# A change to a kernel

A Trainium2 kernel in raw Bass. Each change is traced through the code before it is run; then its result is given, and at the end why.

## The inputs

From the reference program:

~~~python
kernel_name = 'mk_seq_postln_d2_jaxref_r8_2be78f'
~~~

The reference program's inputs, by name, type and shape:

~~~text
L0_attn_x: float32 [1, 1024, 512]
L0_attn_A_log: float32 [512, 16]
L0_attn_D: float32 [512]
L0_attn_x_proj_w: float32 [48, 512]
L0_attn_dt_proj_w: float32 [512, 16]
L0_attn_dt_proj_b: float32 [512]
L0_ffn_W_gate: float16 [1792, 512]
L0_ffn_W_up: float16 [1792, 512]
L0_ffn_W_down: float16 [512, 1792]
L1_attn_wq: float32 [512, 512]
L1_attn_wk: float32 [512, 512]
L1_attn_wv: float32 [512, 512]
L1_attn_wo: float32 [512, 512]
L1_ffn_gate_qweight: int32 [64, 1376]
L1_ffn_gate_scales: float16 [4, 1376]
L1_ffn_gate_zeros: int32 [4, 172]
L1_ffn_up_qweight: int32 [64, 1376]
L1_ffn_up_scales: float16 [4, 1376]
L1_ffn_up_zeros: int32 [4, 172]
L1_ffn_down_qweight: int32 [172, 512]
L1_ffn_down_scales: float16 [11, 512]
L1_ffn_down_zeros: int32 [11, 64]
~~~

## The kernel

This version passes the check below. Parts that the changes do not touch are left out, as marked.

~~~python
import concourse.bass as bass
from concourse import mybir
from contextlib import ExitStack
P = 128
T = 1024
TT = T // P
D = 512
DC = D // P
NS = 16
DTR = 16
F0 = 1792
M0 = F0 // P
F1 = 1376
M1 = (F1 + P - 1) // P
TAIL = F1 - (M1 - 1) * P
NH = 32
HD = D // NH
NP = NH // 2
GH = 4
NG = NH // GH
HALF = 512
EPS = 1e-5
WS = 256.0
# ... lines 24 to 29 stand in the diff
    def __init__(self, eng, sem):
        self.eng, self.sem, self.at = eng, sem, 0
    def done(self, ins):
        ins.then_inc(self.sem, 1)
        self.at = self.at + 1
        self.eng.wait_ge(self.sem, self.at)
    def loop(self, i, per):
        self.base = self.at
        self.at = self.base + i * per
    def end(self, passes, per):
        self.at = self.base + passes * per
def build(nc, x_fm, a_log, d_skip, xw, dtw, wg0, wu0, wd0, wq, wk, wv, wo,
          w1_q, w1_s, w1_z, ident, fold, mask, cos, sin, shifts, out):
    f32, f16, bf16, i32, u8 = mybir.dt.float32, mybir.dt.float16, mybir.dt.bfloat16, mybir.dt.int32, mybir.dt.uint8
# ... lines 44 to 46 left out
    ds = bass.ds
    ctx = ExitStack()
    with ctx:
        arena = ctx.enter_context(nc.sbuf_tensor("arena", [P, 200 * 256], f32))
        def view(kb, cols, dt):
            size = 4 if dt in (f32, i32) else 2
            a = int(kb * 256)
            return arena[:, a:a + cols * size // 4].bitcast(dt) if dt != f32 else arena[:, a:a + cols]
        def small(name, shape, dt=f32):
            return ctx.enter_context(nc.sbuf_tensor(name, shape, dt))
        def sem(name):
            return ctx.enter_context(nc.semaphore(name))
        ps = ctx.enter_context(nc.psum_tensor("ps", [P, 8, HALF], f32))
# ... lines 60 to 72 stand in the diff
        dt_in = view(146, T, f32)
        e_, log_e, small_e = view(150, T, f32), view(194, T, f32), view(198, T, f16)
        wg0_sb = view(158, DC * F0, f16).rearrange("p (c m) -> p c m", c=DC)
        wu0_sb = view(172, DC * F0, f16).rearrange("p (c m) -> p c m", c=DC)
        wd0_sb = view(186, M0 * D, f16).rearrange("p (m d) -> p m d", m=M0)
        xtok = view(16, TT * D, f32).rearrange("p (i d) -> p i d", i=TT)
        xh = view(32, DC * T, f16).rearrange("p (c t) -> p c t", c=DC)
        xl = view(40, DC * T, f16).rearrange("p (c t) -> p c t", c=DC)
        hh = view(48, M0 * T, f16).rearrange("p (m t) -> p m t", m=M0)
        hl = view(76, M0 * T, f16).rearrange("p (m t) -> p m t", m=M0)
        sg = view(104, 2 * T, f32).rearrange("p (b t) -> p b t", b=2)
        h32 = view(112, 2 * T, f32).rearrange("p (b t) -> p b t", b=2)
        wraw = view(0, 2 * DC * D, f32).rearrange("p (b c d) -> p b c d", b=2, c=DC)
        wsp = view(120, 4 * 2 * DC * D, f16).rearrange("p (w s c d) -> p w s c d", w=4, s=2, c=DC)
        ident_sb = small("ident_sb", [P, P])
        fold_sb = small("fold_sb", [P, 2 * NS])
        alog_sb = small("alog_sb", [P, DC, NS])
        negA = small("negA", [P, DC, NS])
        dskip_sb = small("dskip_sb", [P, DC])
        series_sb = small("series_sb", [P, 1])
        square_sb = small("square_sb", [P, 1])
        xw_sb = small("xw_sb", [P, DC, 2 * NS + DTR])
        dtw_sb = small("dtw_sb", [2 * NS + DTR + 1, D])
# ... lines 96 to 101 left out
        tok_stack = view(0, 2 * NH * 64, f16).rearrange("p (w h d) -> p w h d", w=2, h=NH)
        rot_a = view(188, 2 * D, f32).rearrange("p (w h d) -> p w h d", w=2, h=NH)
        rot_b = view(192, 2 * D, f32).rearrange("p (w h d) -> p w h d", w=2, h=NH)
        q_st = view(48, NP * T, f16).rearrange("p (r t) -> p r t", r=NP)
        k_st = view(80, NP * T, f16).rearrange("p (r t) -> p r t", r=NP)
# ... lines 107 to 109 left out
        v_ring = [view(kb, TT * GH * 32, f32).rearrange("p (i a d) -> p i a d", i=TT, a=GH) for kb in (172, 176)]
        k_pad = [view(kb, GH * T, f16).rearrange("p (a t) -> p a t", a=GH) for kb in (112, 120)]
# ... lines 112 to 129 left out
        ld_tab, tables_made = sem("ld_tab"), sem("tables_made")
        q_proj, k_proj, v_proj = sem("q_proj"), sem("k_proj"), sem("v_proj")
        roped, rope_summed, stack_high, stack_low, stacks_set = (
            sem("roped"), sem("rope_summed"), sem("stack_high"), sem("stack_low"), sem("stacks_set"))
        q_turned, k_turned, q_kept, k_kept, v_kept = (
            sem("q_turned"), sem("k_turned"), sem("q_kept"), sem("k_kept"), sem("v_kept"))
        pads_zeroed, v_ones = sem("pads_zeroed"), sem("v_ones")
        k_first = [sem(f"k_first{i}") for i in range(TT)]
        k_padded = [[sem(f"k_padded{slot}_{half}") for half in range(2)] for slot in range(2)]
        v_ringed, ring_full, ring_read = sem("v_ringed"), sem("ring_full"), sem("ring_read")
        m_joined, m_negated, m_rows, r_made = sem("m_joined"), sem("m_negated"), sem("m_rows"), sem("r_made")
        st_full, exp_done, pv_step, o_kept = sem("st_full"), sem("exp_done"), sem("pv_step"), sem("o_kept")
        o_turned, oh_done, ol_done = sem("o_turned"), sem("oh_done"), sem("ol_done")
# ... lines 143 to 186 left out
        def group_order(side):
# ... lines 188 to 200 left out
            while main or side:
# ... lines 202 to 211 left out
                if s <= m + SIDE_FIRST:
                    step = side.pop(0)
                    cols = sum(x[2] for x in SEARCH[step[2]][2]) if step[0] == "search" else 0
                    pe_at = s + (cols * col if cols else 0.45)
                    dve.append(max(dve[-1], pe_at) + (0.4 if step[0] == "out" else 0.0) + 0.07 + (cols or HALF) * 1.04e-3)
                else:
                    step, cost, after = main.pop(0)
                    pe_at = m + cost
                    if after:
                        act.append(max(act[-1], pe_at) + after)
                        exps_of[step[1]] = act[-1]
                        if step[1] == TT // 2 - 1:
                            padded = pe_at + 3.0
                        if step[:2] == ("keys", 0) and step[2][-1] == GH - 1:
                            act[-1] += 0.9
                            kept = act[-1] + 0.2
                order.append(step)
            return order
        NB = 2 * DC + DC
        w_words = [view(kb, NB * P, i32) for kb in (156, 162)]
        w_scales = [view(kb, NB * P, f16) for kb in (168, 171)]
        w_zeros = [view(kb, NB * P // PACK, i32) for kb in (174, 175)]
        w_nib = view(182, NB * P, i32)
        w_full = view(80, NB * P, f32)
        z_nib = view(196, NB * P // 2, f16).bitcast(u8)
        o_half = view(198, D, f16)
        gu = [view(kb, 2 * 2 * DC * P, f16).rearrange("p (s b n) -> p s b n", s=2, b=2 * DC) for kb in (56, 60)]
        wd1 = view(124, 2 * M1 * D, f16).rearrange("p (s m d) -> p s m d", s=2, m=M1)
        h1h = view(102, M1 * T, f16).rearrange("p (m t) -> p m t", m=M1)
        h1l = view(32, M1 * T, f16).rearrange("p (m t) -> p m t", m=M1)
        sg1 = view(0, 2 * T, f32).rearrange("p (b t) -> p b t", b=2)
        h132 = view(8, 2 * T, f32).rearrange("p (b t) -> p b t", b=2)
        shift_sb = small("shift_sb", [P, 1], i32)
        ld_shift = sem("ld_shift")
        ld_w1 = [sem("ld_w1_0"), sem("ld_w1_1")]
        w1_nib, w1_full, w1_scaled, w1_high, w1_low = (
            sem("w1_nib"), sem("w1_full"), sem("w1_scaled"), sem("w1_high"), sem("w1_low"))
        gate1_done, up1_done, silu1_done, h1_done, h1h_done, h1l_done = (
            sem("gate1_done"), sem("up1_done"), sem("silu1_done"), sem("h1_done"), sem("h1h_done"), sem("h1l_done"))
        out_stored = [sem("out_stored0"), sem("out_stored1")]
        ld_xw, ld_small, ld_w0 = sem("ld_xw"), sem("ld_small"), sem("ld_w0")
        ld_x = [sem(f"ld_x{c}") for c in range(DC)]
        ld_wraw = [sem(f"ld_wraw{w}") for w in range(4)]
# ... lines 255 to 261 stand in the diff
        ln_in, ln_taken, var_done, sdev_done, x_normed = sem("ln_in"), sem("ln_taken"), sem("var_done"), sem("sdev_done"), sem("x_normed")
        x_turned, xh_done, xl_done = sem("x_turned"), sem("xh_done"), sem("xl_done")
        gate_done, up_done, silu_done, h_done, hh_done, hl_done = (
            sem("gate_done"), sem("up_done"), sem("silu_done"), sem("h_done"), sem("hh_done"), sem("hl_done"))
        w_high, w_low = sem("w_high"), sem("w_low")
        dve_own, act_own = sem("dve_own"), sem("act_own")
        block = ctx.enter_context(nc.Block())
        @block.sync
        def _(sp):
            sp.dma_start(xw_sb[:], xw.rearrange("(c p) r -> p c r", p=P)).then_inc(ld_xw, 16)
            for c in range(DC):
                sp.dma_start(xT[:, c, :], x_fm[c * P:(c + 1) * P, :]).then_inc(ld_x[c], 16)
            for dst, src in ((fold_sb[:], fold), (dtw_sb[2 * NS:, :], dtw), (dskip_sb[:], d_skip),
# ... lines 275 to 280 stand in the diff
            sp.wait_ge(ln_in, TT)
            for w, src in enumerate((wq, wk, wv, wo)):
                if w >= 2:
                    sp.wait_ge(w_low, w - 1)
                sp.dma_start(wraw[:, w % 2], src.rearrange("(c p) d -> p c d", p=P)).then_inc(ld_wraw[w], 16)
            for dst, src in ((cos_sb[:], cos.rearrange("(i p) d -> p i d", p=P)),
                             (sin_sb[:], sin.rearrange("(i p) d -> p i d", p=P)), (mask_sb[:], mask)):
                sp.dma_start(dst, src).then_inc(ld_tab, 16)
            def pad_keys(g, slot, half):
                at = slice(half * HALF, (half + 1) * HALF)
                for b in range(2):
                    sp.dma_start(k_pad[slot][64 * b:64 * b + 64, b::2, at],
                                 k_st[64 * b:64 * b + 64, ds(2 * g, 2), at]).then_inc(k_padded[slot][half], 16)
            def put_rows(g, use):
                sp.wait_ge(ring_read, use)
                for b in range(2):
                    for r in range(2):
                        sp.dma_start(q_st[64 * b + 48:64 * b + 49, ds(2 * g + r, 1), :],
                                     m_row[2 * r + b:2 * r + b + 1, :].unsqueeze(1)).then_inc(m_rows, 16)
            sp.wait_ge(pads_zeroed, 1)
            for i in range(TT):
                sp.wait_ge(k_kept, i + 1)
                at = slice(i * P, (i + 1) * P)
                for b in range(2):
                    sp.dma_start(k_pad[0][64 * b:64 * b + 64, b::2, at],
                                 k_st[64 * b:64 * b + 64, 0:2, at]).then_inc(k_first[i], 16)
            sp.wait_ge(pads_zeroed, 2)
            for half in range(2):
                pad_keys(1, 1, half)
            sp.wait_ge(q_kept, TT)
            put_rows(0, turned_at(side_steps(False, 0, True)))
            def sync_body(g, slot, first=False, ahead=True):
                if ahead:
                    sp.wait_ge(st_full, EXPS * g + TT // 2 * GH)
                    pad_keys(g + 2, slot, 0)
                put_rows(g + 1, ring_base(g) + turned_at(side_steps(not first, LEAD, ahead)))
                if ahead:
                    sp.wait_ge(st_full, EXPS * (g + 1))
                    pad_keys(g + 2, slot, 1)
            sync_body(0, 0, first=True)
            with sp.Fori(0, 2) as k:
# ... lines 322 to 325 left out
            sp.dma_start(shift_sb[:], shifts).then_inc(ld_shift, 16)
            def load_tile(m, slot):
                sp.dma_start(w_words[slot][:], w1_q[ds(m, 1)].rearrange("m r n -> (m r) n")).then_inc(ld_w1[slot], 16)
                sp.dma_start(w_scales[slot][:], w1_s[ds(m, 1), :].broadcast_to([P, NB * P])).then_inc(ld_w1[slot], 16)
                sp.dma_start(w_zeros[slot][:], w1_z[ds(m, 1), :].broadcast_to([P, NB * P // PACK])).then_inc(ld_w1[slot], 16)
            sp.wait_ge(v_ringed, NG)
            sp.wait_ge(pv_step, (NG - 1) * TT)
            load_tile(0, 0)
            load_tile(1, 1)
            with sp.Fori(1, M1 // 2) as k:
                for u in range(2):
                    sp.wait_ge(w1_nib, 2 * k + u - 1)
                    sp.wait_ge(w1_scaled, 2 * k + u - 1)
                    load_tile(2 * k + u, u)
            sp.wait_ge(w1_nib, M1 - 2)
            sp.wait_ge(w1_scaled, M1 - 2)
            load_tile(M1 - 1, 0)
            for t in range(TT):
                sp.wait_ge(x_normed, 3 * TT + t + 1)
                sp.dma_start(out[0, t * P:(t + 1) * P, :], xn[:, t % 2, :]).then_inc(out_stored[t % 2], 16)
            for u in range(2):
                sp.wait_ge(out_stored[u], 16 * TT // 2)
        @block.tensor
        def _(pe):
            pe.wait_ge(ld_xw, 16)
            for c in range(DC):
                pe.wait_ge(ld_x[c], 16)
                for h in range(2):
                    last = nc.tensor.matmul(banks(6 + h, 1)[0:2 * NS + DTR, :], xw_sb[:, c, :],
                                            xT[:, c, h * HALF:(h + 1) * HALF], start=(c == 0), stop=(c == DC - 1))
            last.then_inc(xp_done, 1)
            def dt_linear(c):
                for h in range(2):
# ... lines 359 to 411 stand in the diff
            def norm_stage(ln, make, turn=True, straight=False, between=None):
                def produce(t, u, first):
                    if not first:
                        pe.wait_ge(ln_taken if ln else x_normed, TT * max(ln - 1, 0) + t + 1 - len(LN_BANKS[ln]))
                    make(t, LN_BANKS[ln][t % 4] if ln == 0 else u).then_inc(ln_in, 1)
                def turn_tile(t, u, first):
                    pe.wait_ge(x_normed, TT * ln + t + 1)
                    if not first:
                        pe.wait_ge(xl_done, TT * ln + t - 1)
                    for c in range(DC):
                        last = nc.tensor.transpose(ps[:, 2 + u, c * P:(c + 1) * P], xn[:, u, c * P:(c + 1) * P], ident_sb[:])
                    last.then_inc(x_turned, 1)
# ... lines 424 to 429 left out
                if not straight:
                    with pe.Fori(2, TT // 2) as k:
# ... lines 432 to 440 left out
            def turn_residual(t, u):
                for c in range(DC):
                    last = nc.tensor.transpose(ps[:, u, c * P:(c + 1) * P], xT[:, c, t * P:(t + 1) * P], ident_sb[:])
                return last
            pe.wait_ge(y_taken, DC)
            def project(w, src_h, src_l, t, bank, signal):
                for c in range(DC):
                    for part, s in ((src_h, 0), (src_l, 0), (src_h, 1)):
                        last = nc.tensor.matmul(banks(bank, 1), part[:, c, ds(t * P, P)], wsp[:, w, s, c, :],
                                                start=(c == 0 and part is src_h and s == 0), stop=(c == DC - 1 and s == 1))
                return last.then_inc(signal, 1) if signal is not None else last
# ... lines 452 to 456 left out
            def gate_up0(m, u, halves=(0, 1), first=False):
                for w, bank, free, signal in ((wg0_sb, 4 - 4 * u, silu_done, gate_done), (wu0_sb, 6 - 4 * u, h_done, up_done)):
                    if not first:
                        pe.wait_ge(free, m - 1)
                    elif halves == (0,):
                        pe.wait_ge(x_normed, bank + 1)
                    for c in range(DC):
                        for part in (xh, xl):
                            for h in halves:
                                last = nc.tensor.matmul(banks(bank + h, 1), w[:, c, ds(m * P, P)],
                                                        part[:, c, h * HALF:(h + 1) * HALF],
                                                        start=(c == 0 and part is xh), stop=(c == DC - 1 and part is xl))
                    if halves != (0,):
                        last.then_inc(signal, 1)
# ... lines 471 to 481 left out
            def down0(t, u):
                for m in range(M0):
                    if isinstance(t, int) and t == 0 and m == M0 - 1:
                        pe.wait_ge(hl_done, M0)
                    for part in (hh, hl):
                        last = nc.tensor.matmul(banks(u, 1), part[:, m, ds(t * P, P)], wd0_sb[:, m, :],
# ... lines 488 to 495 left out
            def turn_stack(w, t):
                pe.wait_ge(stack_low, 2 * t + w + 1)
                for r in range(NP):
                    last = nc.tensor.transpose(turned[:, r * P:(r + 1) * P],
# ... lines 500 to 506 left out
            def search(g, slot, k, use, n):
                i, _, slices = SEARCH[k]
                bank = ring_slot(use, n)
                for a, key, w, col in slices:
                    dst = ps[:, bank, col:col + w]
                    diag = key + w == P * (i + 1)
                    last = nc.tensor.matmul(dst, q_st[:, ds(2 * g + a // 2, 1), i * P:(i + 1) * P].rearrange("p a t -> p (a t)"),
                                            k_pad[slot][:, a, key:key + w], start=True, stop=not diag)
                    if diag:
                        last = nc.tensor.matmul(dst[:, w - P:w], ident_b[:], mask_b[:], start=False, stop=True)
# ... lines 517 to 538 left out
            def turn_maxima(g, use, n):
                pe.wait_ge(m_negated, g + 1)
                bank = ring_slot(use, n)
                dst = ps[:, bank, :].bitcast(f16)
                for i in range(TT):
                    last = nc.tensor.transpose(dst[0:GH, i * P:(i + 1) * P], m_neg[:, i, :], ident_h[:])
                last.then_inc(ring_full, 1)
            def keys(g, slot, j, heads, e):
                w = T - P * j
                bank = 2 + 2 * (e % 2)
                if not (isinstance(g, int) and g == 0 and e < 2):
                    pe.wait_ge(exp_done, EXPS * g + e - 1)
                for b, a in enumerate(heads):
                    row = ds(2 * g + a // 2, 1)
                    for h in range(2 if w > HALF else 1):
                        lo, hi = h * HALF, min(w, (h + 1) * HALF)
                        dst = ps[:, bank + b + h, 0:hi - lo]
                        last = nc.tensor.matmul(dst, k_pad[slot][:, a, j * P:(j + 1) * P],
                                                q_st[:, row, j * P + lo:j * P + hi].rearrange("p a t -> p (a t)"),
                                                start=True, stop=(h == 1))
                        if h == 0:
                            last = nc.tensor.matmul(dst[:, 0:P], mask_b[:], ident_b[:], start=False, stop=True)
                last.then_inc(st_full, 1)
            def values(slot, j, k):
                pieces = value_pieces(j)
                bank, lo, hi, col = pieces[k]
                for a in range(GH):
                    last = nc.tensor.matmul(ps[32 * a:32 * a + 32, bank, lo:hi], v_ring[slot][:, j, a, :],
# ... lines 567 to 569 left out
            def turn_out(use, n, half):
                bank = ring_slot(use, n)
                for b in range(4):
                    i = 4 * half + b
                    last = nc.tensor.transpose(ps[:, bank, b * P:(b + 1) * P], o_raw[:, i * P:(i + 1) * P], ident_sb[:])
# ... lines 575 to 632 left out
            for t in range(TT):
                if t >= 4:
                    pe.wait_ge(ol_done, t - 3)
                for c in range(DC):
                    last = nc.tensor.transpose(ps[:, 4 + t % 4, c * P:(c + 1) * P], o_tok[:, t, c * P:(c + 1) * P], ident_sb[:])
                last.then_inc(o_turned, 1)
# ... lines 639 to 641 left out
            def gate_up1(m, u, halves=(0, 1), first=False):
                for w, bank, free, signal in ((0, 4 - 4 * u, silu1_done, gate1_done), (1, 6 - 4 * u, h1_done, up1_done)):
                    if not first:
                        pe.wait_ge(free, m - 1)
                    for c in range(DC):
                        for s, part in ((0, x3h), (0, x3l), (1, x3h)):
                            for h in halves:
                                last = nc.tensor.matmul(banks(bank + h, 1), gu[u][:, s, w * DC + c, :],
                                                        part[:, c, h * HALF:(h + 1) * HALF],
                                                        start=(c == 0 and s == 0 and part is x3h), stop=(c == DC - 1 and s == 1))
                    if halves != (0,):
                        last.then_inc(signal, 1)
# ... lines 654 to 663 left out
            with pe.Fori(1, M1 // 2) as k:
# ... lines 665 to 667 left out
            def down1(t, u):
                for m in range(M1):
                    if isinstance(t, int) and t == 0 and m == M1 - 1:
                        pe.wait_ge(h1l_done, M1)
                    for part, s in ((h1h, 0), (h1l, 0), (h1h, 1)):
                        last = nc.tensor.matmul(banks(u, 1), part[:, m, ds(t * P, P)], wd1[:, s, m, :],
                                                start=(m == 0 and part is h1h and s == 0), stop=(m == M1 - 1 and s == 1))
                return last
            pe.wait_ge(silu1_done, M1)
            pe.wait_ge(h1l_done, M1 - 1)
            norm_stage(3, down1, turn=False)
        @block.scalar
        def _(act):
            own = Tally(act, act_own)
            nc.scalar.preload_act_table_set("natural_log_exp_and_others")
            act.wait_ge(ld_small, 5 * 16)
            own.done(nc.scalar.activation(negA[:], alog_sb[:], ACT.Exp))
            nc.scalar.mul(negA[:], negA[:], -1.0).then_inc(negA_done, 1)
            act.wait_ge(negA_done, 1)
# ... lines 687 to 692 stand in the diff
                    if c:
                        act.wait_ge(dt_done, c)
                    nc.scalar.activation(e_[:], banks(DT_BANK[c], 2), ACT.Abs).then_inc(z_abs, 1)
# ... lines 696 to 724 stand in the diff
                    nc.scalar.copy(XH[ln][:, :, ds(t * P, P)], ps[:, 2 + u, :].rearrange("p (c t) -> p c t", c=DC)).then_inc(xh_done, 1)
                def root(t, u):
                    act.wait_ge(var_done, TT * ln + t + 1)
                    nc.scalar.activation(sdev[:, u:u + 1], vare[:, u:u + 1], ACT.Sqrt).then_inc(sdev_done, 1)
                root(0, 0)
                root(1, 1)
                with act.Fori(0, TT // 2 - 1) as k:
                    for u in range(2):
                        if turn:
                            high(2 * k + u, u)
                        root(2 * k + u + 2, u)
                if turn:
# ... lines 737 to 743 left out
            def ffn0(m, u, first):
# ... lines 745 to 747 left out
                nc.scalar.activation(sg[:, u, :], banks(4 - 4 * u, 2), ACT.Silu).then_inc(silu_done, 1)
                act.wait_ge(h_done, m + 1)
                nc.scalar.copy(hh[:, m, :], h32[:, u, :]).then_inc(hh_done, 1)
# ... lines 751 to 753 left out
            with act.Fori(2, M0 // 2) as k:
# ... lines 755 to 758 left out
            nc.scalar.copy(mask_b[:], mask_sb[:]).then_inc(tables_made, 1)
            nc.scalar.copy(ident_b[:], ident_sb[:]).then_inc(tables_made, 1)
            nc.scalar.copy(ident_h[:], ident_sb[:]).then_inc(tables_made, 1)
            nc.scalar.preload_act_table_set("natural_log_exp_and_others")
            def keep_queries(t):
                act.wait_ge(q_turned, t + 1)
                nc.scalar.copy(q_st[:, :, ds(t * P, P)], banks(6, 2).bitcast(f16).rearrange("p (r t) -> p r t", r=NP)).then_inc(q_kept, 1)
            def stack(t, first):
                for w in range(2):
# ... lines 768 to 771 left out
                    nc.scalar.copy(dst[:, :, 0:3:2, :] if w == 0 else dst,
                                   rot_a[:, w].unsqueeze(2).broadcast_to([P, NH, 2, HD])).then_inc(stack_high, 1)
                act.wait_ge(v_proj, t + 1)
                nc.scalar.mul(v_tok[:, t, :], banks(qkv_bank(t, 2), 1), 1.0 / WS).then_inc(v_kept, 1)
# ... lines 776 to 781 left out
            def keep_out(g, use):
                act.wait_ge(pv_step, TT * (g + 1))
                act.wait_ge(ring_read, use)
                nc.scalar.copy(o_raw[:], banks(6, 2)).then_inc(o_kept, 1)
            def body(g, first=False):
                e = 0
                for j in range(TT):
# ... lines 789 to 791 left out
                    for heads in exp_units(j):
                        act.wait_ge(st_full, EXPS * g + e + 1)
                        bank, a = 2 + 2 * (e % 2), heads[0]
# ... lines 795 to 798 left out
                        nc.scalar.activation(dst, src, ACT.Exp, scale=float(HD) ** -0.5).then_inc(exp_done, 1)
# ... lines 800 to 807 left out
            def high_out(t):
                act.wait_ge(o_turned, t + 1)
                nc.scalar.copy(oh[:, :, t * P:(t + 1) * P], ps[:, 4 + t % 4, :].rearrange("p (c t) -> p c t", c=DC)).then_inc(oh_done, 1)
# ... lines 811 to 821 left out
            def ffn1(m, u, first):
# ... lines 823 to 825 left out
                nc.scalar.activation(sg1[:, u, :], banks(4 - 4 * u, 2), ACT.Silu, scale=1.0 / WS).then_inc(silu1_done, 1)
                act.wait_ge(h1_done, m + 1)
                nc.scalar.copy(h1h[:, m, :], h132[:, u, :]).then_inc(h1h_done, 1)
# ... lines 829 to 839 left out
        def _(pool):
            for c in range(DC):
                def step(n, u, first):
                    i = n + NS * c
                    pool.wait_ge(scan_done, i + 1)
                    if c == 0:
                        pool.wait_ge(c_kept, n + 1)
                    if not first:
                        pool.wait_ge(y_added, i - 3)
                    nc.gpsimd.tensor_tensor(hC[u][:], hst[:, u % 2, :], c_all[:, n, :], ALU.mult).then_inc(hc_done, 1)
# ... lines 850 to 870 left out
            def stack(t):
                for w in range(2):
                    pool.wait_ge(roped, 2 * t + w + 1)
                    nc.gpsimd.tensor_tensor(rot_a[:, w], rot_a[:, w], rot_b[:, w], ALU.add).then_inc(rope_summed, 1)
                for w in range(2):
                    pool.wait_ge(stack_high, 2 * t + w + 1)
                    at = 16 if w == 0 else 32
                    nc.gpsimd.tensor_tensor(tok_stack[:, w, :, at:at + HD], rot_a[:, w], tok_stack[:, w, :, 0:HD],
                                            ALU.subtract).then_inc(stack_low, 1)
            with pool.Fori(0, TT) as t:
# ... lines 881 to 885 left out
            def ring_values(g, slot, first=False):
                if not first:
                    pool.wait_ge(pv_step, TT * (g - 1))
                nc.gpsimd.tensor_copy(v_ring[slot][:, :, :, 0:HD],
                                      v_tok[:, :, ds(g * GH * HD, GH * HD)].rearrange("p i (a d) -> p i a d", a=GH)).then_inc(v_ringed, 1)
            ring_values(0, 0, True)
            ring_values(1, 1, True)
            with pool.Fori(1, NG // 2) as k:
                for u in range(2):
                    ring_values(2 * k + u, u)
            for m in range(2):
                pool.wait_ge(w1_full, m + 1)
                nc.gpsimd.tensor_tensor(w_full[:], w_full[:], w_scales[m][:], ALU.mult).then_inc(w1_scaled, 1)
            keep(2)
            with pool.Fori(1, M1 // 2) as k:
                for u in range(2):
                    pool.wait_ge(w1_full, 2 * k + u + 1)
                    nc.gpsimd.tensor_tensor(w_full[:], w_full[:], w_scales[u][:], ALU.mult).then_inc(w1_scaled, 1)
            pool.wait_ge(w1_full, M1)
            nc.gpsimd.tensor_tensor(w_full[:], w_full[:], w_scales[0][:], ALU.mult).then_inc(w1_scaled, 1)
        @block.vector
# ... lines 907 to 913 stand in the diff
            nc.vector.memset(dt_in[2 * NS:4 * NS, :], 1.0).then_inc(consts_made, 1)
            own.done(nc.vector.memset(bc[:], 0.0))
            dve.wait_ge(xp_done, 1)
            R = 2 * NS
            own.done(nc.vector.tensor_copy(bc[0:R, :], banks(6, 2)[0:R, :]))
            own.done(nc.vector.tensor_tensor(rest[0:R, :], banks(6, 2)[0:R, :], bc[0:R, :], ALU.subtract))
# ... lines 920 to 927 stand in the diff
                elif part == 1:
# ... lines 929 to 971 stand in the diff
                    return banks(LN_BANKS[ln][t % len(LN_BANKS[ln])], 1)
                def take(t):
                    dve.wait_ge(ln_in, TT * ln + t + 1)
                    if scale is None:
                        return
                    dve.wait_ge(x_kept, TT * (ln - 1) + t + 1)
                    src = xtok[:, t, :]
                    if ln == 3:
                        nc.vector.tensor_scalar(o_half[:], bank(t), scale, None, ALU.mult).then_inc(ln_taken, 1)
                        dve.wait_ge(ln_taken, TT * (ln - 1) + t + 1)
                        own.done(nc.vector.tensor_tensor(src, src, o_half[:], ALU.add))
                    else:
                        nc.vector.scalar_tensor_tensor(src, bank(t), scale, src, ALU.mult, ALU.add).then_inc(ln_taken, 1)
                        dve.wait_ge(ln_taken, TT * (ln - 1) + t + 1)
                def stats(t):
                    return nc.vector.bn_stats(st6[:], bank(t) if scale is None else xtok[:, t, :])
                def variance(t, u):
                    own.done(nc.vector.bn_aggr(mv[:, u, :], st6[:]))
                    nc.vector.tensor_scalar(vare[:, u:u + 1], mv[:, u, 1:2], EPS, None, ALU.add).then_inc(var_done, 1)
                def root_taken(t, u):
                    dve.wait_ge(sdev_done, TT * ln + t + 1)
                    own.done(nc.vector.reciprocal(rstd[:], sdev[:, u:u + 1]))
                def normalise(t, u):
                    if ln == 3 and t >= 2:
                        dve.wait_ge(out_stored[u], 16 * (t // 2))
                    elif ln or t >= 2:
# ... lines 998 to 1000 left out
                    src = bank(t) if scale is None else xtok[:, t, :]
                    nc.vector.tensor_scalar(xn[:, u, :], src, mv[:, u, 0:1], rstd[:], ALU.subtract, ALU.mult).then_inc(x_normed, 1)
                def low(t, u):
                    dve.wait_ge(xh_done, TT * ln + t + 1)
                    nc.vector.tensor_tensor(XL[ln][:, :, ds(t * P, P)], ps[:, 2 + u, :].rearrange("p (c t) -> p c t", c=DC),
                                            XH[ln][:, :, ds(t * P, P)], ALU.subtract).then_inc(xl_done, 1)
                take(0)
                own.done(stats(0))
# ... lines 1009 to 1026 left out
            def weight_low(w):
                dve.wait_ge(w_high, w + 1)
                nc.vector.scalar_tensor_tensor(wsp[:, w, 1], wraw[:, w % 2], WS, wsp[:, w, 0], ALU.mult, ALU.subtract).then_inc(w_low, 1)
            def ffn0(m, u, first):
# ... lines 1031 to 1034 left out
                nc.vector.tensor_tensor(h32[:, u, :], sg[:, u, :], banks(6 - 4 * u, 2), ALU.mult).then_inc(h_done, 1)
                dve.wait_ge(hh_done, m + 1)
                nc.vector.tensor_tensor(hl[:, m, :], h32[:, u, :], hh[:, m, :], ALU.subtract).then_inc(hl_done, 1)
# ... lines 1038 to 1045 left out
            def rope(w, t):
# ... lines 1047 to 1054 left out
                nc.vector.tensor_tensor(rot_b[:, w, :, h2:HD], src[:, :, 0:h2], tab(sin_sb, h2, HD), ALU.mult).then_inc(roped, 1)
# ... lines 1056 to 1175 left out
def kernel(**inputs):
# ... lines 1177 to 1188 left out
    def tiles(kind, rows):
        per = P if kind != "zeros" else P // PACK
        at = np.zeros((M1, rows, 3 * DC, per), get["L1_ffn_gate_" + kind].dtype)
        for i, name in enumerate(("gate", "up")):
            a = get[f"L1_ffn_{name}_{kind}"].reshape(DC, rows, -1)
            for m in range(M1):
                part = a[:, :, m * per:(m + 1) * per]
                at[m, :, i * DC:(i + 1) * DC, :part.shape[2]] = part.transpose(1, 0, 2)
        a = get["L1_ffn_down_" + kind]
        for m in range(M1):
            part = a[m * rows:(m + 1) * rows]
# ... lines 1200 to 1222 left out
~~~

## The check

Each version is built for the chip and then run in the instruction-level simulator with its race detector on. The run must end, and the outputs must be finite and agree with the reference within bounds. A version can fail by a data race, a semaphore race, a deadlock, NaN or inf, wrong values, a read of memory that it has not written, or a refusal by the build. The simulator fills memory that was never written with NaN and refuses most reads of bytes that still belong to an earlier tile. The race detector takes semaphore waits and drains, with what follows from them, as order. Queue order serves between TensorE's matmuls and transposes, except in the row-tile case below; on another engine it does not order a compute instruction's write after an earlier compute instruction's read, whatever the distance. It also counts as data races, when nothing orders them, two engines on one PSUM bank and 32-partition quadrant, reads included; two matmuls from different row tiles of one tiling mode into one bank and quadrant; and two Pool instructions in which different Q7 cores both read or both write the same 16 partitions, the cores being counted from each operand's start partition. A wait on an engine's compute instruction covers its earlier compute instructions. Most reads of SBUF or PSUM bytes last written under another tensor's name are refused, padding included.

## Change 1, to the kernel above

~~~diff
--- before.py
+++ after.py
@@ -24,6 +24,8 @@
 PACK = 8
 SERIES = 2.0 ** -7
 DT_BANK = (4, 6, 4, 4)
+TURN_BANK = (2, 4, 4, 4)
+SUB = P // 2
 LN_BANKS = ((4, 5, 6, 7), (0, 1), (0, 1), (0, 1))
 LAG = 4
 class Tally:
@@ -60,13 +62,19 @@
         def banks(a, n):
             return ps[:, a:a + n, :].rearrange("p b n -> p (b n)")
         xT = view(0, DC * T, f32).rearrange("p (c t) -> p c t", c=DC)
-        dt_ = view(16, DC * T, f32).rearrange("p (c t) -> p c t", c=DC)
-        dtx = view(32, DC * T, f32).rearrange("p (c t) -> p c t", c=DC)
+        dt_ = view(16, 2 * T, f32).rearrange("p (c t) -> p c t", c=2)
+        dtx = view(32, T, f32)
+        dtx_tok = [view(kb, 2 * T, f16).rearrange("p (s q d) -> p s q d", s=2, q=TT) for kb in (36, 40)]
+        diag = [view(kb, 2 * TT * SUB, f16).rearrange("p (s q t) -> p s q t", s=2, q=TT)
+                for kb in (24, 26, 28, 30, 44, 46, 140, 142, 154, 172, 174, 176, 178, 180, 182, 184)]
+        b_tok = view(156, 2 * TT * NS, f16).rearrange("p (s q n) -> p s q n", s=2, q=TT)
+        ident64 = view(157, SUB, f16)
+        b_rows = view(128, T, f32)
         c_all = view(48, NS * T, f32).rearrange("p (n t) -> p n t", n=NS)
         dA = view(112, 2 * T, f32).rearrange("p (b t) -> p b t", b=2)
         hst = view(120, 2 * T, f32).rearrange("p (b t) -> p b t", b=2)
         hC = [view(kb, T, f32) for kb in (128, 132, 186, 190)]
-        sel = view(136, 2 * NS * P, bf16).rearrange("p (n m) -> p n m", n=2 * NS)
+        sel = view(136, NS * P, bf16).rearrange("p (n m) -> p n m", n=NS)
         bc = view(144, T, bf16)
         rest = view(108, T, f32)
         mid = view(104, T, bf16)
@@ -255,7 +263,11 @@
         sel_built, consts_made = sem("sel_built"), sem("consts_made")
         xp_done, bc_split, dtin_done, negA_done = sem("xp_done"), sem("bc_split"), sem("dtin_done"), sem("negA_done")
         dtl_done, z_abs, softlog, dt_done = sem("dtl_done"), sem("z_abs"), sem("softlog"), sem("dt_done")
-        b_bcast, c_bcast, c_kept = sem("b_bcast"), sem("c_bcast"), sem("c_kept")
+        c_bcast, c_kept = sem("c_bcast"), sem("c_kept")
+        b_kept, b_turned, b_high, diag_built, ident64_made = (
+            sem("b_kept"), sem("b_turned"), sem("b_high"), sem("diag_built"), sem("ident64_made"))
+        z_pos, dtx_done, dtx_turned, tok_high_done, tok_low_done = (
+            sem("z_pos"), sem("dtx_done"), sem("dtx_turned"), sem("tok_high_done"), sem("tok_low_done"))
         dA_done, dbx_done, scan_done, hc_done = sem("dA_done"), sem("dbx_done"), sem("scan_done"), sem("hc_done")
         y_added, y_taken = sem("y_added"), sem("y_taken")
         x_kept = sem("x_kept")
@@ -275,6 +287,7 @@
                              (alog_sb[:], a_log.rearrange("(c p) n -> p c n", p=P)), (ident_sb[:], ident)):
                 sp.dma_start(dst, src).then_inc(ld_small, 16)
             sp.dma_start(wg0_sb[:], wg0.rearrange("(c p) m -> p c m", p=P)).then_inc(ld_w0, 16)
+            sp.wait_ge(dbx_done, DC * NS)
             sp.dma_start(wu0_sb[:], wu0.rearrange("(c p) m -> p c m", p=P)).then_inc(ld_w0, 16)
             sp.wait_ge(y_added, DC * NS)
             sp.dma_start(wd0_sb[:], wd0.rearrange("(m p) d -> p m d", p=P)).then_inc(ld_w0, 16)
@@ -359,53 +372,72 @@
                     last = nc.tensor.matmul(banks(DT_BANK[c] + h, 1), dtw_sb[2 * NS:, c * P:(c + 1) * P],
                                             dt_in[2 * NS:2 * NS + DTR + 1, h * HALF:(h + 1) * HALF], start=True, stop=True)
                 last.then_inc(dtl_done, 1)
-            def bcast(row, bank, signal):
+            def bcast(n):
                 for h in range(2):
-                    last = nc.tensor.matmul(banks(bank + h, 1), sel[:, row, :], bc[:, h * HALF:(h + 1) * HALF],
+                    last = nc.tensor.matmul(banks(4 + h, 1), sel[:, n, :], bc[:, h * HALF:(h + 1) * HALF],
                                             start=True, stop=True)
-                last.then_inc(signal, 1)
+                last.then_inc(c_bcast, 1)
             def add_y(slot, start, stop):
                 for h in range(2):
                     last = nc.tensor.matmul(banks(6 + h, 1), ident_sb[:], hC[slot][:, h * HALF:(h + 1) * HALF],
                                             start=start, stop=stop)
                 last.then_inc(y_added, 1)
+            def turn_rows():
+                for q in range(TT):
+                    last = nc.tensor.transpose(ps[:, 0, q * NS:(q + 1) * NS], b_rows[0:NS, q * P:(q + 1) * P], ident_sb[0:NS, 0:NS])
+                last.then_inc(b_turned, 1)
+            def turn_dtx(c):
+                pe.wait_ge(dtx_done, c + 1)
+                for q in range(TT):
+                    last = nc.tensor.transpose(ps[:, TURN_BANK[c] + q // 4, (q % 4) * P:(q % 4 + 1) * P], dtx[:, q * P:(q + 1) * P], ident_sb[:])
+                last.then_inc(dtx_turned, 1)
+            def make_dbx(n, c):
+                i = n + NS * c
+                if i >= 2:
+                    pe.wait_ge(scan_done, i - 1)
+                if c == 0:
+                    pe.wait_ge(diag_built, n + 1)
+                if n == 0:
+                    pe.wait_ge(tok_low_done, c + 1)
+                for q in range(TT):
+                    for k, (s, e) in enumerate(((0, 0), (0, 1), (1, 0))):
+                        for r in range(2):
+                            rows = slice(SUB * r, SUB * r + SUB)
+                            last = nc.tensor.matmul(ps[:, 2 * (i % 2) + r, q * SUB:(q + 1) * SUB], dtx_tok[c % 2][rows, s, q, :],
+                                                    diag[n][rows, e, q, :], start=(k == 0), stop=(k == 2))
+                last.then_inc(dbx_done, 1)
             pe.wait_ge(dtin_done, 1)
             pe.wait_ge(ld_small, 5 * 16)
             dt_linear(0)
+            pe.wait_ge(b_kept, 1)
+            turn_rows()
             pe.wait_ge(bc_split, 1)
             dt_linear(1)
             pe.wait_ge(sel_built, 1)
+            pe.wait_ge(z_pos, 1)
+            bcast(0)
+            turn_dtx(0)
             for c in range(DC):
-                if c and c + 1 < DC:
-                    if c == 1:
-                        pe.wait_ge(c_kept, NS)
-                    else:
-                        pe.wait_ge(dt_done, c + 1)
-                    dt_linear(c + 1)
-                def step(n, u, lagged, start=False, stop=False, first=False):
+                for n in range(NS):
                     i = n + NS * c
-                    if not first:
-                        pe.wait_ge(scan_done, i - 1)
-                    bcast(n, 2 * (u % 2), b_bcast)
-                    if c == 0:
-                        if first and u == 0:
-                            pe.wait_ge(z_abs, 1)
-                            pe.wait_ge(dt_done, 1)
-                        else:
-                            pe.wait_ge(c_kept, n)
-                        bcast(n + NS, 4, c_bcast)
-                    if lagged:
+                    make_dbx(n, c)
+                    if c == 0 and n + 1 < NS:
+                        pe.wait_ge(c_kept, n + 1)
+                        bcast(n + 1)
+                    if 1 <= c < DC - 1 and n == 1:
+                        dt_linear(c + 1)
+                    if c + 1 < DC and n == (NS - 1 if c == 0 else 11):
+                        if c == 0:
+                            pe.wait_ge(c_kept, NS)
+                        turn_dtx(c + 1)
+                    if i >= LAG:
                         pe.wait_ge(hc_done, i - LAG + 1)
-                        if start and c:
-                            pe.wait_ge(y_taken, c)
-                        if start and c == 0:
-                            pe.wait_ge(dt_done, 2)
-                        add_y((u - LAG) % 4, start, stop)
-                for n in range(8):
-                    step(n, n % 4, c > 0 or n >= LAG, start=(n == LAG), stop=(n == LAG - 1), first=(c == 0 and n < 2))
-                with pe.Fori(2, NS // 4) as k:
-                    for u in range(4):
-                        step(4 * k + u, u, True)
+                        if n == LAG:
+                            if c:
+                                pe.wait_ge(y_taken, c)
+                            else:
+                                pe.wait_ge(z_pos, 2)
+                        add_y(i % 4, n == LAG, n == LAG - 1)
             for n in range(NS - LAG, NS):
                 pe.wait_ge(hc_done, (DC - 1) * NS + n + 1)
                 add_y(n % 4, False, n == NS - 1)
@@ -687,6 +719,8 @@
             act.wait_ge(xp_done, 1)
             act.wait_ge(consts_made, 4)
             nc.scalar.copy(dt_in[2 * NS:2 * NS + DTR, :], banks(6, 2)[2 * NS:2 * NS + DTR, :]).then_inc(dtin_done, 1)
+            nc.scalar.copy(b_rows[0:NS, :].rearrange("p (q r t) -> p r q t", q=TT, r=2),
+                           banks(6, 2)[0:NS, :].rearrange("p (r q t) -> p r q t", q=TT, r=2)).then_inc(b_kept, 1)
             def soft_log(c, part):
                 if part == 0:
                     act.wait_ge(dtl_done, c + 1)
@@ -696,29 +730,38 @@
                     act.wait_ge(z_abs, c + 1)
                     own.done(nc.scalar.activation(e_[:], e_[:], ACT.Exp, scale=-1.0))
                 elif part == 1:
-                    nc.scalar.activation(dt_[:, c, :], e_[:], ACT.Square, bias=square_sb[:], scale=3.0 ** -0.5).then_inc(softlog, 1)
+                    nc.scalar.activation(dt_[:, c % 2, :], e_[:], ACT.Square, bias=square_sb[:], scale=3.0 ** -0.5).then_inc(softlog, 1)
                     nc.scalar.activation(small_e[:], e_[:], ACT.Relu, bias=series_sb[:], scale=-1.0).then_inc(softlog, 1)
+                elif part == 2:
+                    nc.scalar.activation(log_e[:], e_[:], ACT.Ln, bias=1.0).then_inc(softlog, 1)
                 else:
-                    nc.scalar.activation(log_e[:], e_[:], ACT.Ln, bias=1.0).then_inc(softlog, 1)
-            for part in range(3):
+                    if c:
+                        act.wait_ge(dtx_turned, c)
+                    nc.scalar.activation(dtx[:], banks(DT_BANK[c], 2), ACT.Relu).then_inc(z_pos, 1)
+            def tok_high(c):
+                act.wait_ge(dtx_turned, c + 1)
+                nc.scalar.copy(dtx_tok[c % 2][:, 0].rearrange("p q d -> p (q d)"), banks(TURN_BANK[c], 2)).then_inc(tok_high_done, 1)
+            for part in range(4):
                 soft_log(0, part)
             for c in range(DC):
                 act.wait_ge(dt_done, c + 1)
-                def step(n, u, first):
+                def step(n):
                     i = n + NS * c
-                    if not (c == 0 and first):
+                    if i >= 2:
                         act.wait_ge(scan_done, i - 1)
-                    nc.scalar.activation(dA[:, u, :], dt_[:, c, :], ACT.Exp, scale=negA[:, c, ds(n, 1)]).then_inc(dA_done, 1)
+                    nc.scalar.activation(dA[:, i % 2, :], dt_[:, c % 2, :], ACT.Exp, scale=negA[:, c, n:n + 1]).then_inc(dA_done, 1)
                     if c == 0:
                         act.wait_ge(c_bcast, n + 1)
                         nc.scalar.copy(c_all[:, n, :], banks(4, 2)).then_inc(c_kept, 1)
-                for n in range(4):
-                    step(n, n % 2, n < 2)
-                    if n < 3 and c + 1 < DC:
-                        soft_log(c + 1, n)
-                with act.Fori(2, NS // 2) as k:
-                    for u in range(2):
-                        step(2 * k + u, u, False)
+                for n in range(NS):
+                    step(n)
+                    if c == 0 and n == 0:
+                        tok_high(0)
+                        soft_log(1, 3)
+                    if c + 1 < DC and 2 <= n < (5 if c == 0 else 6):
+                        soft_log(c + 1, (0, 1, 2)[n - 2] if c == 0 else (0, 3, 1, 2)[n - 2])
+                    if c + 1 < DC and n == (NS - 1 if c == 0 else 11):
+                        tok_high(c + 1)
             def norm_stage(ln, turn=True):
                 def high(t, u):
                     act.wait_ge(x_turned, TT * ln + t + 1)
@@ -907,7 +950,8 @@
         def _(dve):
             own = Tally(dve, dve_own)
             dve.wait_ge(ld_small, 5 * 16)
-            nc.vector.tensor_copy(sel[:], fold_sb[:].unsqueeze(2).broadcast_to([P, 2 * NS, P])).then_inc(sel_built, 1)
+            nc.vector.tensor_copy(sel[:], fold_sb[:, NS:].unsqueeze(2).broadcast_to([P, NS, P])).then_inc(sel_built, 1)
+            nc.vector.tensor_tensor(ident64[:], ident_sb[:, 0:SUB], ident_sb[:, SUB:P], ALU.add).then_inc(ident64_made, 1)
             nc.vector.tensor_scalar(dskip_sb[:], dskip_sb[:], 1.0, None, ALU.add).then_inc(consts_made, 1)
             nc.vector.memset(square_sb[:], -(3.0 ** 0.5) / 4).then_inc(consts_made, 1)
             nc.vector.memset(series_sb[:], SERIES).then_inc(consts_made, 1)
@@ -920,8 +964,20 @@
             own.done(nc.vector.tensor_copy(mid[0:R, :], rest[0:R, :]))
             own.done(nc.vector.tensor_copy(bc[R:2 * R, :], mid[0:R, :]))
             nc.vector.tensor_tensor(bc[2 * R:3 * R, :], rest[0:R, :], mid[0:R, :], ALU.subtract).then_inc(bc_split, 1)
+            dve.wait_ge(b_turned, 1)
+            b_src = ps[:, 0, 0:TT * NS].rearrange("p (q n) -> p q n", q=TT)
+            nc.vector.tensor_copy(b_tok[:, 0], b_src).then_inc(b_high, 1)
+            dve.wait_ge(b_high, 1)
+            nc.vector.tensor_tensor(b_tok[:, 1], b_src, b_tok[:, 0], ALU.subtract).then_inc(b_high, 1)
+            dve.wait_ge(b_high, 2)
+            dve.wait_ge(ident64_made, 1)
+            def build_diag(n):
+                mask64 = ident64[:].unsqueeze(1).broadcast_to([P, TT, SUB])
+                nc.vector.tensor_tensor(diag[n][:, 0], mask64, b_tok[:, 0, :, n:n + 1].broadcast_to([P, TT, SUB]), ALU.mult)
+                nc.vector.tensor_tensor(diag[n][:, 1], mask64, b_tok[:, 1, :, n:n + 1].broadcast_to([P, TT, SUB]),
+                                        ALU.mult).then_inc(diag_built, 1)
             def make_dt(c, part):
-                d = dt_[:, c, :]
+                d = dt_[:, c % 2, :]
                 if part == 0:
                     dve.wait_ge(softlog, 3 * c + 1)
                     own.done(nc.vector.scalar_tensor_tensor(d, d, 13.0 / 16, e_[:], ALU.add, ALU.mult))
@@ -929,43 +985,45 @@
                     dve.wait_ge(softlog, 3 * c + 3)
                     own.done(nc.vector.copy_predicated(log_e[:], small_e[:].bitcast(mybir.dt.uint16), d))
                 elif part == 2:
-                    dve.wait_ge(z_abs, c + 1)
-                    nc.vector.scalar_tensor_tensor(d, banks(DT_BANK[c], 2), 0.0, log_e[:], ALU.max, ALU.add).then_inc(dt_done, 1)
+                    dve.wait_ge(z_pos, c + 1)
+                    nc.vector.tensor_tensor(d, dtx[:], log_e[:], ALU.add).then_inc(dt_done, 1)
                 else:
                     dve.wait_ge(dt_done, c + 1)
-                    own.done(nc.vector.tensor_tensor(dtx[:, c, :], d, xT[:, c, :], ALU.mult))
-            def dbx(n, u, c):
-                i = n + NS * c
-                dve.wait_ge(b_bcast, i + 1)
-                nc.vector.tensor_tensor(banks(2 * (u % 2), 2), dtx[:, c, :], banks(2 * (u % 2), 2), ALU.mult).then_inc(dbx_done, 1)
-            def scan(n, u, c, first=False):
+                    nc.vector.tensor_tensor(dtx[:].rearrange("p (q r t) -> p r q t", q=TT, r=2), d.rearrange("p (r q t) -> p r q t", q=TT, r=2),
+                                            xT[:, c, :].rearrange("p (r q t) -> p r q t", q=TT, r=2), ALU.mult).then_inc(dtx_done, 1)
+            def tok_low(c):
+                dve.wait_ge(tok_high_done, c + 1)
+                nc.vector.tensor_tensor(dtx_tok[c % 2][:, 1].rearrange("p q d -> p (q d)"), banks(TURN_BANK[c], 2),
+                                        dtx_tok[c % 2][:, 0].rearrange("p q d -> p (q d)"), ALU.subtract).then_inc(tok_low_done, 1)
+            def scan(n, c):
                 i = n + NS * c
                 dve.wait_ge(dA_done, i + 1)
                 dve.wait_ge(dbx_done, i + 1)
-                if not first:
+                if i >= 2:
                     dve.wait_ge(hc_done, i - 1)
-                nc.vector.tensor_tensor_scan(hst[:, u % 2, :], dA[:, u % 2, :], banks(2 * (u % 2), 2), 0.0, ALU.mult, ALU.add).then_inc(scan_done, 1)
+                nc.vector.tensor_tensor_scan(hst[:, i % 2, :], dA[:, i % 2, :], banks(2 * (i % 2), 2), 0.0, ALU.mult, ALU.add).then_inc(scan_done, 1)
             def take_y(c):
                 dve.wait_ge(y_added, NS * (c + 1))
                 nc.vector.scalar_tensor_tensor(xT[:, c, :], xT[:, c, :], dskip_sb[:, c:c + 1], banks(6, 2),
                                                ALU.mult, ALU.add).then_inc(y_taken, 1)
+            build_diag(0)
+            build_diag(1)
             for part in range(4):
                 make_dt(0, part)
+            build_diag(2)
+            tok_low(0)
             dve.wait_ge(consts_made, 4)
             for c in range(DC):
-                for n in range(8):
-                    dbx(n, n % 4, c)
-                    scan(n, n % 4, c, c == 0 and n < 2)
+                for n in range(NS):
+                    if c + 1 < DC and n == (NS - 1 if c == 0 else 13):
+                        tok_low(c + 1)
+                    scan(n, c)
                     if c and n == 3:
                         take_y(c - 1)
-                    if c == 0 and 2 <= n < 6:
-                        make_dt(1, n - 2)
-                    elif n >= 4 and c and c + 1 < DC:
-                        make_dt(c + 1, n - 4)
-                with dve.Fori(2, NS // 4) as k:
-                    for u in range(4):
-                        dbx(4 * k + u, u, c)
-                        scan(4 * k + u, u, c)
+                    if c == 0 and n + 3 < NS:
+                        build_diag(n + 3)
+                    if c + 1 < DC and 6 <= n < 10:
+                        make_dt(c + 1, n - 6)
             take_y(DC - 1)
             def norm_stage(ln, scale, turn=True):
                 def bank(t):
~~~

### Trace

1. Hunks in diff order.
 - Constants: `TURN_BANK` and `SUB = 64`.
 - Views: two-slot `dt_`, single `dtx`, `dtx_tok`, sixteen `diag`, `b_tok`, `ident64`, `b_rows`, halved `sel`.
 - Semaphores: `b_bcast` goes; `b_kept`, `b_turned`, `b_high`, `diag_built`, `ident64_made`, `z_pos`, `dtx_done`, `dtx_turned`, `tok_high_done` and `tok_low_done` come.
 - Sync: the `wu0` load waits for `dbx_done` 64.
 - Tensor: B is turned in bank 0, dtx in banks 2-3 or 4-5, and dB·x is made by 64-row matmuls into banks 0-3; loops are unrolled.
 - Scalar: adds a copy of the B rows from banks 6-7, a Relu of z into `dtx`, and `tok_high`.
 - Vector: adds the B split, `build_diag` and `tok_low`; drops `dbx`.

2. Views, in KiB. `dt_` is 2·1024·4 = 8, at 16-24. The diags are 2·8·64·2 bytes = 2 each: 24-32, 44-48, 140-144, 154-156, 172-178 and 178-186. `dtx` is 32-36 and `dtx_tok` 36-44. `sel` shrinks to 4, at 136-140. `b_tok` is 512 bytes at 156, and `ident64` 128 bytes at 157, below `wg0_sb` at 158. The diags at 172-186 lie under `wu0_sb`; `sp.wait_ge(dbx_done, DC * NS)` holds that load until the last PE read. `b_rows` shares 128-132 with `hC[0]`; Pool writes that after a scan, which follows `b_turned` through DVE and `diag_built`. No clash.

3. Index map. `"p (q r t) -> p r q t"` puts token 512r+64q+t at column 128q+64r+t. After the transpose, partition 64r+t of chunk q holds that token. The diag row is `ident64[p, t]` times B. The output goes to `ps[:, 2 * (i % 2) + r, q * SUB:(q + 1) * SUB]`, which is column 512r+64q+t of the bank pair: the original token order. `sel` takes `fold_sb[:, NS:]`, so row n is the former row n+16, the C row. The values agree.

4. Do the 64-row matmuls put two row tiles into one bank? r=0 writes bank 0 or 2 and r=1 writes bank 1 or 3, always. For each q, k runs 0, 1, 2 with `start=(k == 0)`. The Trainium skill's PSUM page says such a start clears a bank's bits but not its data, and earlier q columns are already complete. No collision between row tiles arises here.

5. The new scalar copy. ACT runs `act.wait_ge(xp_done, 1)`, `act.wait_ge(consts_made, 4)`, the `dt_in` copy from `banks(6, 2)[2 * NS:2 * NS + DTR, :]`, and then the copy from `banks(6, 2)[0:NS, :]` with `.then_inc(b_kept, 1)`. The old copy reads partitions 32-47, quadrant 1. The new one reads partitions 0-15, quadrant 0, of banks 6 and 7.

6. Who else is on that quadrant? DVE, after `dve.wait_ge(xp_done, 1)`, runs `tensor_copy(bc[0:R, :], banks(6, 2)[0:R, :])` and then the subtract into `rest[0:R, :]`, which reads the same banks. With R = 32 both are quadrant 0. So ACT and DVE both read banks 6 and 7, quadrant 0, after the same `xp_done` 1.

7. Does any wait order the two? `consts_made` 4 reaches ACT from `memset(dt_in[2 * NS:4 * NS, :], 1.0)`, which DVE issues before its reads of bank 6; it covers the memset and earlier work, not the later reads. ACT waits for neither `dve_own` nor `bc_split` before the B copy. In the other direction, DVE's first wait descending from `b_kept` is `dve.wait_ge(b_turned, 1)`, which stands after the `bc_split` instruction and so after both reads. `own.done` only waits for DVE itself. ACT's earlier `dtin_done` increment goes to PE. Nothing orders the pair.

8. Would reads alone count? The Trainium skill's PSUM page says that any two different engines on one bank and quadrant collide, ScalarE reads with VectorE reads included, and the check counts reads too. The earlier `dt_in` copy escaped because it lies in another quadrant. The access is unordered on every schedule.

9. Remaining PSUM handoffs. PE's `dt_linear(1)` overwrites banks 6-7 after `b_kept` and `bc_split`, so both readers are done. `bcast(0)` overwrites banks 4-5 after `z_pos` 1; for c=0 the Abs comes earlier on ACT and the Relu is that increment. `tok_high` and `tok_low` read one bank pair in turn, by `tok_high_done`.

10. Does `add_y` at c=0, n=4 start bank 6 too early? `z_pos` 2 comes from the Relu at n=0, while the Abs of chunk 1 is issued after ACT's step 2. But PE has run `pe.wait_ge(c_kept, n + 1)` with value 5, raised in ACT's step 4, after the Abs. That wait covers it.

11. Does Relu for chunk 1 read z early? It has no `dtl_done` wait, but `act.wait_ge(dtx_turned, c)` for value 1 comes from a PE transpose issued after `dt_linear(1)`. Covered.

12. Progress. `tok_low(1)` precedes `scan(15)` on DVE; ACT's step 15 needs `scan_done` 14 and `c_bcast` 16, and PE's `turn_dtx(1)` needs `c_kept` 16 and `dtx_done` 2, made after `scan(9)`. For c=1, n=11, `make_dbx` waits for `scan_done` 26, and `turn_dtx(2)` for the `dtx_done` made after `scan(9)` of that chunk, index 25. `dt_linear(2)` in banks 4-5 follows the `tok_low_done` 2 wait at c=1, n=0. No cycle appears.

13. Weighing. Layout, arithmetic and later handoffs hold, and the build shows no refused operand. The fault met first is at the start of the kernel: the unordered ACT copy of B against DVE's reads of banks 6-7, quadrant 0. The forecast is a data race reported as a PSUM bank conflict.

Verdict before the run: it fails with a data race (chance of passing: 5 in 100).

### Result

The version failed with a data race.

~~~text
PsumBankConflict: PSUM bank conflict (core 0): Activation READ(ps) and the earlier DVE READ(ps) both use PSUM bank 6, partitions 0-31, and nothing orders them: the earlier instruction is DVE instruction #8 and engine Activation is only synchronized with DVE instructions through #6.
Prior Instruction I-10311 : DVE TensorCopy wait:S[xp_done]>=1 out=[dt.bfloat16@arena_set+73728:[[102400, 32], [1, 1024]]] in=[dt.float32@ps_set+3072:[[4096, 32], [1, 1024]]]  update:S[dve_own]++1
Current Instruction I-8856 : ACT TensorCopy out=[dt.float32@arena_set+32768:[[51200, 16], [64, 2], [128, 8], [1, 64]]] in=[dt.float32@ps_set+3072:[[4096, 16], [1, 1024]]]  update:S[b_kept]++1
~~~

## Trying a fix

Steps 6 and 7 found it: DVE instruction #8 is the copy into `bc[0:R, :]`, while Activation's `consts_made` wait covers only #6, the `dt_in` memset. Waiting for `bc_split` before the `b_rows` copy covers #8 and the following subtract on banks 6 and 7.

~~~diff
--- before.py
+++ after.py
@@ -720,4 +720,5 @@
             act.wait_ge(consts_made, 4)
             nc.scalar.copy(dt_in[2 * NS:2 * NS + DTR, :], banks(6, 2)[2 * NS:2 * NS + DTR, :]).then_inc(dtin_done, 1)
+            act.wait_ge(bc_split, 1)
             nc.scalar.copy(b_rows[0:NS, :].rearrange("p (q r t) -> p r q t", q=TT, r=2),
                            banks(6, 2)[0:NS, :].rearrange("p (r q t) -> p r q t", q=TT, r=2)).then_inc(b_kept, 1)
~~~

`bc_split` is raised after both DVE reads of banks 6 and 7, so the copy of B follows them. DVE reaches that increment without needing `b_kept` or `b_turned`, and `dtin_done` is still raised before the new wait, so no cycle forms. The semaphore stays at one increment. The remaining risk is a second race, a wrong layout or a value error in the long rewritten scan, which the first fault may have hidden. Chance of passing: 82 in 100.

The patched version passed the check.

The run confirms that the order added before the `b_rows` copy clears the conflict and that no second fault shows; the patched version was not run on a chip. The patch cures the fault with more order than needed: the last conflicting read is the subtract into `rest`, and `bc_split` comes three DVE instructions later. The B copy, and the softplus work behind it on ACT, give up their overlap with those three.

## Why change 1 failed

The deciding rule is that two different engines may not be in one PSUM bank and 32-partition quadrant unordered, reads included. The check applies it, and the Trainium skill's PSUM page states it. Before the change the only ACT read of what the first product left in these banks was the `dt_in` copy, on partitions 32-47, which is another quadrant.

A chip can be harmed: the PSUM page reports ScalarE-read with VectorE-read raising `PSUM_COLLISION`, with wrong data. Whether the two reads overlap on a chip here was not run.

The trace in hindsight. Steps 5 to 8 decided it, and they hold. Recounted and holding: each diag at 2 KiB, the wait for `c_kept` 5 in step 10, and in step 12 `scan_done` 14, `scan_done` 26 and scan index 25. The pass of the patched version settles, for the simulator, the doubts closed in steps 2 to 4 and 9 to 12: slots, token order, row tiles, handoffs and progress. Steps 2 and 12 could not be closed from the printed lines alone, since some buffers are defined, and Pool's loop over the steps is written, in lines left out; there the pass is what settles them.

To carry over. When a copy out of PSUM is added on a second engine, check its bank and 32-partition quadrant against every access by other engines, reads included, before it and after it. For each such pair find a wait that orders the two, in either direction; a wait on an earlier instruction of the other engine does not cover a later access.
